# A change to a kernel

A Trainium2 kernel in Tile for eight cores. Each change is traced through the code before it is run; then its result is given, and at the end why.

## The inputs

From the reference program:

~~~python
kernel_name = 'mk_adaln_ffn_d1_seqx_r4_f331c0'
_drawn_inputs = setup_float32
def setup_float32(seed: int=0):
    np.random.seed(seed)
    _w = jnp.asarray
    def _rec_inputs():
        import jax
        import jax.numpy as jnp
        _rk = jax.random.key(0)
        x = -7.109e-05 + 0.9999 * jax.random.normal(jax.random.fold_in(_rk, 1), (16, 256, 256), jnp.float32)
        _lenS = 256 - jax.random.randint(jax.random.fold_in(_rk, 7), (16,), 0, max(1, 256 // 4) + 1, jnp.int32)
        _lenS2 = 256 - jax.random.randint(jax.random.fold_in(_rk, 8), (16,), 0, max(1, 256 // 4) + 1, jnp.int32)
        cond_1024 = 0.00386106 + 1.00199 * jax.random.normal(jax.random.fold_in(_rk, 11), (16, 256), jnp.float32)
        return (x, cond_1024)
    x, cond_1024 = _rec_inputs()
    def _L0_cond_setup():
        import jax, jax.numpy as jnp
        import numpy as np
        import math
        IN_F = 256
        OUT_F = 256
        B = 16
        L = 1024
        key = jax.random.key(0)
        k1, k2, k3 = jax.random.split(key, 3)
        Efou = jax.random.normal(k1, (B, L, IN_F), dtype=jnp.float32)
        y = jax.random.normal(k2, (B, IN_F), dtype=jnp.float32)
        weight = jax.random.normal(k3, (1, OUT_F, IN_F, 1), dtype=jnp.float32)
        return {'Efou': Efou, 'y': y, 'weight': weight}
    _L0_cond_all = _L0_cond_setup()
    _L0_cond_in = {k: v for k, v in _L0_cond_all.items() if k in ('weight',)}
    del _L0_cond_all
    def _L0_ffn_setup():
        import jax, jax.numpy as jnp
        import numpy as np
        NUM_EXPERTS = 8
        TOP_K = 2
        key = jax.random.key(0)
        ks = jax.random.split(key, 6)
        B, S, D, F = (2, 512, 256, 1024)
        E = NUM_EXPERTS
        sd = 1.0 / np.sqrt(D)
        sf = 1.0 / np.sqrt(F)
        return {'x': jax.random.normal(ks[0], (B, S, D), dtype=jnp.float32), 'gate_w': jax.random.normal(ks[1], (E, D), dtype=jnp.float32) * sd, 'w1': jax.random.uniform(ks[2], (F, E, D), dtype=jnp.float32, minval=-sd, maxval=sd), 'b1': jax.random.uniform(ks[3], (E, F), dtype=jnp.float32, minval=-sd, maxval=sd), 'w2': jax.random.uniform(ks[4], (D, E, F), dtype=jnp.float32, minval=-sf, maxval=sf), 'b2': jax.random.uniform(ks[5], (E, D), dtype=jnp.float32, minval=-sf, maxval=sf)}
    _L0_ffn_all = _L0_ffn_setup()
    _L0_ffn_in = {k: v for k, v in _L0_ffn_all.items() if k in ('gate_w', 'w1', 'b1', 'w2', 'b2')}
    del _L0_ffn_all
    return {'x': x, 'cond_1024': cond_1024, 'L0_cond_weight': _L0_cond_in['weight'], 'L0_ffn_gate_w': _L0_ffn_in['gate_w'], 'L0_ffn_w1': _L0_ffn_in['w1'], 'L0_ffn_b1': _L0_ffn_in['b1'], 'L0_ffn_w2': _L0_ffn_in['w2'], 'L0_ffn_b2': _L0_ffn_in['b2']}
def setup_float32(seed=0):
    import zlib
    import numpy as np
    out = dict(_drawn_inputs(seed))
    spreads = {}
    factors = {'L0_ffn_b1': 8.0, 'L0_ffn_b2': 6.725}
    for name, (base, spread) in spreads.items():
        noise = np.random.default_rng([zlib.crc32(name.encode()), seed]).standard_normal(out[name].shape)
        drawn = base * np.exp(spread * noise) if base else spread * noise
        out[name] = jnp.asarray(drawn.astype(out[name].dtype))
    for name, factor in factors.items():
        out[name] = (out[name] * factor).astype(out[name].dtype)
    return out
def setup_inputs():
    return {k: jnp.asarray(v).astype(jnp.bfloat16) for k, v in setup_float32(0).items()}
~~~

## The kernel

This version passes the check below.

~~~python
import concourse.bass as bass
from concourse import libnrt, mybir
BF = mybir.dt.bfloat16
F32 = mybir.dt.float32
ALU = mybir.AluOpType
AF = mybir.ActivationFunctionType
AX = mybir.AxisListType
GROUPS = [list(range(8))]
ALL = ("core_a", "core_b", "hbm")
WIN = ((0, 64), (0, 112), (32, 144), (48, 144))
BASE = 144
XS = 64
CHUNKS = ((0, 32), (32, 64), (64, 112), (112, 144))
KT = 16
BYROW = 112
WARM = 5
def input_shard_spec():
    return {
        "x": (ALL, None, None),
        "cond_1024": (ALL, None),
    }
def route_to_rank0(arm):
    base = arm.logical - arm.logical % 8
    dst = libnrt.PhysicalAddress.from_phys(libnrt.logical_to_physical_core_id(base, 0))
    def mask(r):
        return libnrt.get_dma_mask_from_physical(libnrt.logical_to_physical_core_id(base + r, 0), dst.phys)
    return dst, mask(arm.logical % 8), sum(mask(r).bit_count() for r in range(1, 8))
def kernel(tc, ins, outs):
    nc = tc.nc
    PE, V, A, G = nc.tensor, nc.vector, nc.scalar, nc.gpsimd
    out = outs[0]
    x_d, y_d, w_d, g_d = ins["x"], ins["cond_1024"], ins["L0_cond_weight"], ins["L0_ffn_gate_w"]
    w1_d, b1_d, w2_d, b2_d = ins["L0_ffn_w1"], ins["L0_ffn_b1"], ins["L0_ffn_w2"], ins["L0_ffn_b2"]
    pid = nc.partition_id()
    nch = len(CHUNKS)
    with (
        tc.sbuf_pool(name="cst", bufs=1) as cst,
        tc.psum_pool(name="pmm", bufs=2) as pmm,
        tc.psum_pool(name="pl2", bufs=2) as pl2,
        tc.psum_pool(name="pac", bufs=2) as pac,
        tc.tile_pool(name="dra", bufs=1, space=bass.MemoryType.DRAM) as dra,
    ):
        def S(shape, dt, name):
            return cst.tile(shape, dt, name=name)
        wnat = S([128, 2, 256], BF, "wnat")
        yg = S([16, 256], BF, "yg")
        b1n = S([8, 128], BF, "b1n")
        x = S([128, 2, 2, 256], BF, "x")
        w1n = S([128, 8, 256], BF, "w1n")
        w2n = S([128, 2, 1024], BF, "w2n")
        b2bc = S([128, 256], BF, "b2bc")
        ident = S([128, 128], BF, "ident")
        ones = S([128, 512], BF, "ones")
        tri = S([128, 128], BF, "tri")
        iota = S([128, BASE + XS, 8], BF, "iota")
        earlier = S([128, 8, 8], F32, "earlier")
        mhalf = S([128, 4], F32, "mhalf")
        dcol = [S([128, 8, 2, hi - lo], BF, "d%d" % i) for i, (lo, hi) in enumerate(CHUNKS)]
        rcol = [S([128, 8, 2, hi - lo], BF, "r%d" % i) for i, (lo, hi) in enumerate(CHUNKS)]
        dsh = S([128, 8, 2, XS], BF, "dsh")
        rsh = S([128, 8, 2, XS], BF, "rsh")
        ysh = S([XS, 256], BF, "ysh")
        zsh = S([128, XS // KT, 256], BF, "zsh")
        ovf = S([128, 8], F32, "ovf")
        zrow = dra.tile([BYROW * 8, 256], BF, name="zrow")
        erow = S([128, 8], F32, "erow")
        ovfs = S([128, 8, 8], F32, "ovfs")
        ngr = [(hi - lo) // KT for lo, hi in CHUNKS]
        ysb = [S([128, n, 256], BF, "y%d" % i) for i, n in enumerate(ngr)]
        zsb = [S([128, n, 256], BF, "z%d" % i) for i, n in enumerate(ngr)]
        xr = S([128, 4, 256], F32, "xr")
        ob = [S([128, 256], BF, "o%d" % t) for t in range(4)]
        fin = [S([128, 8, 256], BF, "f%d" % t) for t in range(4)]
        shared = [t[:] for t in (*rcol, *zsb, *fin, rsh, zsh, ovfs)]
        with (
            tc.collective(replica_groups=GROUPS, shared_outs=shared, sems=2 * nch + 9) as cc,
            tc.manual_schedule(),
        ):
            sems = list(cc.sems)
            nc.sync.dma_start(out=wnat[:], in_=w_d[:].rearrange("z (t p) i u -> p t (z i u)", p=128))
            nc.scalar.dma_start(out=yg[0:2, :], in_=y_d[:])
            nc.sync.dma_start(out=x[:], in_=x_d[:].rearrange("b (t p) l -> p b t l", p=128))
            nc.scalar.dma_start(out=yg[2:10, :], in_=g_d[:])
            nc.sync.dma_start(out=w1n[:], in_=w1_d[:, bass.ds(pid, 1), :].rearrange("(t p) e d -> p t (e d)", p=128))
            nc.sync.dma_start(out=w2n[:], in_=w2_d[:, bass.ds(pid, 1), :].rearrange("(t p) e f -> p t (e f)", p=128))
            nc.sync.dma_start(out=b1n[:], in_=b1_d[bass.ds(pid, 1), :].rearrange("e (c p) -> (e c) p", p=128))
            nc.sync.dma_start(out=b2bc[:], in_=b2_d[bass.ds(pid, 1), :].to_broadcast([128, 256]))
            tiny = S([128, 1], F32, "tiny")
            V.memset(tiny[:], 0.0)
            A.activation(tiny[:], tiny[:], AF.Exp)
            V.memset(ident[:], 0.0)
            V.memset(ones[:], 1.0)
            V.memset(mhalf[:], -0.5)
            G.affine_select(out=ident[:], in_=ident[:], compare_op=ALU.not_equal, fill=1.0, base=0, pattern=[[-1, 128]], channel_multiplier=1)
            G.affine_select(out=tri[:], in_=ones[:, 0:128], compare_op=ALU.is_ge, fill=0.0, base=0, pattern=[[1, 128]], channel_multiplier=-1)
            G.iota(iota[:], [[1, BASE + XS], [0, 8]], base=1, channel_multiplier=0, allow_small_or_imprecise_dtypes=True)
            G.iota(erow[:], [[1, 8]], base=-7, channel_multiplier=0, allow_small_or_imprecise_dtypes=True)
            V.memset(earlier[:], 1.0)
            G.affine_select(out=earlier[:], in_=earlier[:], compare_op=ALU.is_gt, fill=0.0, base=0, pattern=[[1, 8], [-1, 8]], channel_multiplier=0)
            pd = pmm.tile([128, 512], F32, tag="mm", name="pd")
            for _ in range(WARM):
                PE.matmul(pd[:], ones[:, 0:128], ones[:], start=True, stop=True)
            pw = pac.tile([128, 2, 256], BF, tag="ac", name="pw")
            pyg = pac.tile([128, 2, 16], BF, tag="ac", name="pyg")
            for ih in range(2):
                for ot in range(2):
                    PE.transpose(pw[:, ih, ot * 128:(ot + 1) * 128], wnat[:, ot, ih * 128:(ih + 1) * 128], ident[:])
            for ih in range(2):
                PE.transpose(pyg[:, ih, 0:10], yg[0:10, ih * 128:(ih + 1) * 128], ident[0:10, 0:10])
            wT = S([128, 2, 256], BF, "wT")
            wsq = S([128, 2, 256], BF, "wsq")
            ygT = S([128, 2, 10], F32, "ygT")
            gTb = S([128, 2, 8], BF, "gTb")
            y2 = S([128, 2, 2], BF, "y2")
            A.activation(wsq[:], pw[:], AF.Square)
            A.copy(out=wT[:], in_=pw[:])
            V.tensor_copy(out=gTb[:], in_=pyg[:, :, 2:10])
            V.tensor_copy(out=ygT[:], in_=pyg[:, :, 0:10])
            xT = [[S([128, 256], BF, "xT%d%d" % (b, lh)) for lh in range(2)] for b in range(2)]
            px10 = pl2.tile([128, 4, 512], BF, tag="l2", name="px10")
            pxs = [[pmm.tile([128, 2, 128], BF, tag="mm", name="px0%d" % lh)[:] for lh in range(2)],
                   [px10[:, 0, 0:256].rearrange("p (i c) -> p i c", i=2), pmm.tile([128, 2, 128], BF, tag="mm", name="px11")[:]]]
            xy = S([128, 2, 2, 256], BF, "xy")
            for b in range(2):
                for lh in range(2):
                    for ih in range(2):
                        PE.transpose(pxs[b][lh][:, ih, :], x[:, b, ih, lh * 128:(lh + 1) * 128], ident[:])
            for b, lh, eng in ((0, 0, V.tensor_copy), (0, 1, V.tensor_copy), (1, 0, V.tensor_copy), (1, 1, A.copy)):
                eng(out=xT[b][lh][:].rearrange("p (i c) -> p i c", i=2), in_=pxs[b][lh])
            V.tensor_tensor(out=y2[:], in0=ygT[:, :, 0:2], in1=ygT[:, :, 0:2], op=ALU.mult)
            for ih in range(2):
                V.tensor_scalar(out=xy[:, ih, 0, :], in0=x[:, 0, ih, :], scalar1=ygT[:, ih, 0:1], scalar2=None, op0=ALU.mult)
                A.activation(xy[:, ih, 1, :], x[:, 1, ih, :], AF.Copy, scale=ygT[:, ih, 1:2])
            sma = pl2.tile([128, 4, 256], F32, tag="l2", name="sma")
            smb = pl2.tile([128, 4, 256], F32, tag="l2", name="smb")
            pv = sma[:, 0, 0:32].rearrange("p (b i e) -> p b i e", b=2, i=2)
            pl = pmm.tile([128, 4, 8], F32, tag="mm", name="pl")[:]
            pn = sma[:, 3, 0:4].rearrange("p (o b) -> p o b", o=2)
            pp = smb[:, 2, 0:32].rearrange("p (t e) -> p t e", t=4)
            def gate_part(b):
                for ih in range(2):
                    for lh in range(2):
                        PE.matmul(pv[:, b, ih, :], xT[b][lh][:, ih * 128:(ih + 1) * 128], gTb[:, lh, :], start=(lh == 0), stop=(lh == 1))
            gate_part(0)
            for ot in range(2):
                for ih in range(2):
                    PE.matmul(pn[:, ot, :], wsq[:, ih, ot * 128:(ot + 1) * 128], y2[:, ih, :], start=(ih == 0), stop=(ih == 1))
            gate_part(1)
            vy = S([128, 2, 2, 8], F32, "vy")
            vhi = S([128, 2, 2, 8], BF, "vhi")
            vlo = S([128, 2, 2, 8], BF, "vlo")
            ybc = ygT[:, :, 0:2].rearrange("p i b -> p b i").unsqueeze(3).to_broadcast([128, 2, 2, 8])
            V.tensor_tensor(out=vhi[:], in0=pv, in1=ybc, op=ALU.mult)
            V.tensor_tensor(out=vy[:], in0=pv, in1=ybc, op=ALU.mult)
            nrm = S([128, 4], F32, "nrm")
            dn = S([128, 4], F32, "dn")
            V.tensor_scalar(out=nrm[:].rearrange("p (b o) -> p o b", b=2), in0=pn, scalar1=256e-8, scalar2=None, op0=ALU.add)
            G.tensor_tensor(out=dn[:], in0=nrm[:], in1=mhalf[:], op=ALU.pow)
            V.tensor_tensor(out=vlo[:], in0=vy[:], in1=vhi[:], op=ALU.subtract)
            for t in range(4):
                b, ot = divmod(t, 2)
                for ih in range(2):
                    PE.matmul(pl[:, t, :], wT[:, ih, ot * 128:(ot + 1) * 128], vhi[:, b, ih, :], start=(t == 0 and ih == 0), stop=False, skip_group_check=True)
            for t in range(4):
                b, ot = divmod(t, 2)
                for ih in range(2):
                    PE.matmul(pl[:, t, :], wT[:, ih, ot * 128:(ot + 1) * 128], vlo[:, b, ih, :], start=False, stop=(ih == 1), skip_group_check=True)
            srt = S([128, 4, 8], F32, "srt")
            mask = S([128, 4, 8], BF, "mask")
            posb = S([128, 4, 8], BF, "posb")
            lg = S([128, 4, 8], F32, "lg")
            ex = S([128, 4, 8], F32, "ex")
            for t in range(4):
                V.max(out=srt[:, t, :], in_=pl[:, t, :])
            V.tensor_tensor(out=mask[:], in0=pl, in1=srt[:, :, 1:2].to_broadcast([128, 4, 8]), op=ALU.is_ge)
            h = S([128, 4, 256], BF, "h")
            ph = [pac.tile([128, 2, 256], F32, tag="ac", name="ph%d" % ot) for ot in range(2)]
            for ot in range(2):
                for ih in range(2):
                    PE.matmul(ph[ot][:], wT[:, ih, ot * 128:(ot + 1) * 128], xy[:, ih, :, :], start=(ih == 0), stop=(ih == 1))
            PE.matmul(pp, tri[:], mask[:], start=True, stop=False)
            for u in range(3):
                n = 3 - u
                PE.matmul(pp[:, u + 1:4, :], ones[:, 0:128], mask[:, u, :].unsqueeze(1).to_broadcast([128, n, 8]), start=False, stop=(u == 2))
            pc = smb[:, 3, 0:8]
            for t in range(4):
                PE.matmul(pc, ones[:, 0:128], mask[:, t, :], start=(t == 0), stop=(t == 3), skip_group_check=True)
            def tokens(ot, b):
                A.activation(h[:, 2 * b + ot, :], ph[ot][:, b, :], AF.Copy, scale=dn[:, 2 * b + ot:2 * b + ot + 1])
            tokens(0, 0)
            tokens(1, 0)
            tokens(0, 1)
            tokens(1, 1)
            V.tensor_copy(out=lg[:], in_=pl)
            V.tensor_tensor(out=ex[:], in0=lg[:], in1=srt[:, :, 0:1].to_broadcast([128, 4, 8]), op=ALU.subtract)
            V.tensor_tensor(out=posb[:], in0=pp, in1=mask[:], op=ALU.mult)
            w1T = S([128, 2, 1024], BF, "w1T")
            w2T = S([128, 8, 256], BF, "w2T")
            b1T = S([128, 8], F32, "b1T")
            def w1_transpose(dh):
                p1 = pmm.tile([128, 1024], BF, tag="mm", name="p1")
                for fc in range(8):
                    PE.transpose(p1[:, fc * 128:(fc + 1) * 128], w1n[:, fc, dh * 128:(dh + 1) * 128], ident[:])
                return p1
            p2 = {}
            def w2_transpose(f0, f1):
                if f0 == 0:
                    p2[0] = pl2.tile([128, 8, 256], BF, tag="l2", name="p2")
                for fc in range(f0, f1):
                    for dh in range(2):
                        PE.transpose(p2[0][:, fc, dh * 128:(dh + 1) * 128], w2n[:, dh, fc * 128:(fc + 1) * 128], ident[:])
            def w2_out(q, eng):
                (A.copy if eng else V.tensor_copy)(out=w2T[:, 2 * q:2 * q + 2, :], in_=p2[0][:, 2 * q:2 * q + 2, :])
            P = [S([128, hi - lo, 8], BF, "P%d" % t) for t, (lo, hi) in enumerate(WIN)]
            def one_hot(ci, tiles=range(4)):
                lo, hi = CHUNKS[ci]
                for t in tiles:
                    wl, wh = WIN[t]
                    a, b = max(lo, wl), min(hi, wh)
                    if a < b:
                        V.tensor_tensor(out=P[t][:, a - wl:b - wl, :], in0=iota[:, a:b, :], in1=posb[:, t, :].unsqueeze(1).to_broadcast([128, b - a, 8]), op=ALU.is_equal)
            Psh = S([128, XS, 8], BF, "Psh")
            posx = S([128, 8], BF, "posx")
            offp = S([128, 8, 8], F32, "offp")
            off = S([128, 8], F32, "off")
            def one_hot_shared():
                cc.wait_inc(sems[2 * nch + 6], cc_wait_ovf, acquire=[ovfs[:]])
                V.tensor_tensor(out=offp[:], in0=ovfs[:].rearrange("p r e -> p e r"), in1=earlier[:, bass.ds(pid, 1), :].to_broadcast([128, 8, 8]), op=ALU.mult)
                V.tensor_reduce(out=off[:], in_=offp[:], axis=AX.X, op=ALU.add)
                V.tensor_tensor(out=off[:], in0=off[:], in1=posb[:, 3, :], op=ALU.add)
                V.scalar_tensor_tensor(out=posx[:], in0=posb[:, 3, :], scalar=BASE + 0.5, in1=off[:], op0=ALU.is_gt, op1=ALU.mult)
                V.tensor_tensor(out=Psh[:], in0=iota[:, BASE:BASE + XS, :], in1=posx[:].unsqueeze(1).to_broadcast([128, XS, 8]), op=ALU.is_equal)
            def gather_shared(dh):
                pg = pac.tile([128, 64, 8], F32, tag="ac", name="pg")
                PE.matmul(pg[:, 0:XS, :], h[:, 3, dh * 128:(dh + 1) * 128], Psh[:], start=True, stop=True)
                (A.copy if dh else V.tensor_copy)(out=dsh[:, :, dh, :], in_=pg[:, 0:XS, :].rearrange("p c e -> p e c"))
            rs = [S([128, n, 2, XS], BF, "rs%d" % n) for n in (4, 2, 1)]
            def dispatch_shared():
                inc = cc.remote_dma_broadcast_einops(
                    rsh[:].rearrange("p r a b -> p r (a b)"), dsh[:].rearrange("p r a b -> p r (a b)"),
                    remote_sem=sems[2 * nch + 4], rearrange="R p S f -> S p R f")
                cc.wait_inc(sems[2 * nch + 4], inc, acquire=[rsh[:]])
            def sum_shared():
                V.tensor_tensor(out=rs[0][:], in0=rsh[:, 0:4], in1=rsh[:, 4:8], op=ALU.add)
                V.tensor_tensor(out=rs[1][:], in0=rs[0][:, 0:2], in1=rs[0][:, 2:4], op=ALU.add)
                V.tensor_tensor(out=rs[2][:], in0=rs[1][:, 0:1], in1=rs[1][:, 1:2], op=ALU.add)
            pgt = {}
            def gather(ci, dh, pool, tag):
                lo, hi = CHUNKS[ci]
                n = hi - lo
                order = sorted((t for t, (wl, wh) in enumerate(WIN) if max(lo, wl) < min(hi, wh)), key=lambda t: (max(lo, WIN[t][0]) - min(hi, WIN[t][1]), t))
                assert WIN[order[0]][0] <= lo and WIN[order[0]][1] >= hi
                pg = pool.tile([128, 64, 8] if tag == "ac" else [128, 128, 8], F32, tag=tag, name="pg")
                pgt[ci, dh] = pg
                for k, t in enumerate(order):
                    wl, wh = WIN[t]
                    a, b = max(lo, wl), min(hi, wh)
                    PE.matmul(pg[:, a - lo:b - lo, :], h[:, t, dh * 128:(dh + 1) * 128], P[t][:, a - wl:b - wl, :], start=(k == 0), stop=(k == len(order) - 1))
            def gather_out(ci, dh, eng):
                n = CHUNKS[ci][1] - CHUNKS[ci][0]
                (A.copy if eng else V.tensor_copy)(out=dcol[ci][:, :, dh, :], in_=pgt[ci, dh][:, 0:n, :].rearrange("p c e -> p e c"))
            def dispatch(ci):
                inc = cc.remote_dma_broadcast_einops(
                    rcol[ci][:].rearrange("p r a b -> p r (a b)"), dcol[ci][:].rearrange("p r a b -> p r (a b)"),
                    remote_sem=sems[ci], rearrange="R p S f -> S p R f")
                cc.wait_inc(sems[ci], inc, acquire=[rcol[ci][:]])
            rep = S([128, 4, 8], F32, "rep")
            sm = S([128, 4], F32, "sm")
            top = S([128, 4, 8], F32, "top")
            prb = S([128, 4, 8], BF, "prb")
            def softmax():
                V.memset(srt[:, :, 2:8], 3.0e38)
                for t in range(4):
                    V.match_replace(out=rep[:, t, :], in_to_replace=srt[:, t, :], in_values=lg[:, t, :], imm_value=-3.0e38)
                V.tensor_tensor(out=top[:], in0=rep[:], in1=lg[:], op=ALU.not_equal)
                V.tensor_reduce(out=sm[:], in_=ex[:], axis=AX.X, op=ALU.add)
                V.reciprocal(sm[:], sm[:])
                V.tensor_tensor(out=ex[:], in0=ex[:], in1=sm[:].unsqueeze(2).to_broadcast([128, 4, 8]), op=ALU.mult)
                V.tensor_tensor(out=prb[:], in0=ex[:], in1=top[:], op=ALU.mult)
            one_hot(0)
            V.tensor_scalar(out=ovf[:], in0=pc, scalar1=float(BASE), scalar2=0.0, op0=ALU.subtract, op1=ALU.max)
            inc = cc.remote_dma_broadcast_einops(ovfs[:], ovf[:], remote_sem=sems[2 * nch + 6], repeat="R p f -> S p R f")
            cc_wait_ovf = inc
            V.tensor_tensor(out=ex[:], in0=ex[:], in1=dn[:].unsqueeze(2).to_broadcast([128, 4, 8]), op=ALU.mult)
            A.activation(ex[:], ex[:], AF.Exp)
            p1a = w1_transpose(0)
            V.tensor_copy(out=w1T[:, 0, :], in_=p1a[:])
            w2_transpose(0, 2)
            gather(0, 0, pac, "ac")
            gather(0, 1, pac, "ac")
            p1b = w1_transpose(1)
            gather_out(0, 0, 0)
            gather_out(0, 1, 1)
            dispatch(0)
            A.activation(tiny[:], tiny[:], AF.Gelu_apprx_tanh)
            nsh = XS // KT
            kts = [list(range(wl // KT, wh // KT)) for wl, wh in WIN]
            Sc = [S([128, len(kts[t]) + (nsh if t == 3 else 0), 128], BF, "S%d" % t) for t in range(4)]
            PWs = S([128, XS * 8], BF, "PWs")
            PW = [S([128, (wh - wl) * 8], BF, "PW%d" % t) for t, (wl, wh) in enumerate(WIN)]
            def weights(t):
                wl, wh = WIN[t]
                V.tensor_tensor(out=PW[t][:].rearrange("p (c e) -> p c e", e=8), in0=P[t][:], in1=prb[:, t, :].unsqueeze(1).to_broadcast([128, wh - wl, 8]), op=ALU.mult)
                if t == 3:
                    V.tensor_tensor(out=PWs[:].rearrange("p (c e) -> p c e", e=8), in0=Psh[:], in1=prb[:, 3, :].unsqueeze(1).to_broadcast([128, XS, 8]), op=ALU.mult)
            def weights_T_shared():
                ps = pac.tile([128, 8, 128], BF, tag="ac", name="pS")
                for k in range(nsh):
                    PE.transpose(ps[:, k, :], PWs[:, k * 128:(k + 1) * 128], ident[:])
                V.tensor_copy(out=Sc[3][:, len(kts[3]):, :], in_=ps[:, 0:nsh, :])
            def weights_T(t):
                n = len(kts[t])
                ps = pac.tile([128, 8, 128], BF, tag="ac", name="pS")
                for k in range(n):
                    PE.transpose(ps[:, k, :], PW[t][:, k * 128:(k + 1) * 128], ident[:])
                V.tensor_copy(out=Sc[t][:, 0:n, :], in_=ps[:, 0:n, :])
            hid = [S([128, 8, (hi - lo) * 8], BF, "hid%d" % i) for i, (lo, hi) in enumerate(CHUNKS)]
            l2acc = {}
            def l1(ci, fc):
                n = CHUNKS[ci][1] - CHUNKS[ci][0]
                ps = pmm.tile([128, 512], F32, tag="mm", name="ps")
                for dh in range(2):
                    PE.matmul(ps[:, 0:8 * n].rearrange("p (s c) -> p s c", s=8), w1T[:, dh, fc * 128:(fc + 1) * 128], rcol[ci][:, :, dh, :], start=(dh == 0), stop=(dh == 1))
                A.activation(hid[ci][:, fc, :].rearrange("p (c s) -> p c s", s=8), ps[:, 0:8 * n].rearrange("p (s c) -> p c s", s=8), AF.Gelu_apprx_tanh, bias=b1T[:, fc:fc + 1])
            def l2(ci, fc, groups):
                if fc == 0 and ci not in l2acc:
                    l2acc[ci] = pl2.tile([128, 4, 256], F32, tag="l2", name="po")
                for g in groups:
                    PE.matmul(l2acc[ci][:, g, :], hid[ci][:, fc, g * 128:(g + 1) * 128], w2T[:, fc, :], start=(fc == 0 and g % 2 == 0), stop=(fc == 7), skip_group_check=True)
            def l2_out(ci, g0, g1):
                V.tensor_tensor(out=ysb[ci][:, g0:g1, :], in0=l2acc[ci][:, g0:g1, :], in1=b2bc[:].unsqueeze(1).to_broadcast([128, g1 - g0, 256]), op=ALU.add)
            hsh = S([128, 8, XS], BF, "hsh")
            psh = {}
            def l1_shared():
                psh[0] = pac.tile([128, 8, 64], F32, tag="ac", name="psh")
                for fc in range(8):
                    for dh in range(2):
                        PE.matmul(psh[0][:, fc, 0:XS], w1T[:, dh, fc * 128:(fc + 1) * 128], rs[2][:, 0, dh, :], start=(dh == 0), stop=(dh == 1))
            def gelu_shared(fc):
                A.activation(hsh[:, fc, :], psh[0][:, fc, 0:XS], AF.Gelu_apprx_tanh, bias=b1T[:, fc:fc + 1])
            def l2_shared(fc):
                if fc == 0:
                    l2acc["sh"] = pac.tile([128, 256], F32, tag="ac", name="psy")
                PE.matmul(l2acc["sh"][0:XS, :], hsh[:, fc, :], w2T[:, fc, :], start=(fc == 0), stop=(fc == 7))
            def back_shared():
                V.tensor_tensor(out=ysh[:], in0=l2acc["sh"][0:XS, :], in1=b2bc[0:XS, :], op=ALU.add)
                inc = cc.remote_dma_broadcast_einops(zsh[:], ysh[:], remote_sem=sems[2 * nch + 5], repeat="R (k c) f -> S (c R) k f", sizes={"k": nsh, "c": KT})
                cc.wait_inc(sems[2 * nch + 5], inc, acquire=[zsh[:]])
            def send_back(ci):
                inc = cc.remote_dma_broadcast_einops(
                    zsb[ci][:], ysb[ci][:], remote_sem=sems[nch + ci], rearrange="R (c S) k f -> S (c R) k f", sizes={"c": 16, "S": 8, "R": 8})
                cc.wait_inc(sems[nch + ci], inc, acquire=[zsb[ci][:]])
            acc = {}
            def combine(t, kt_list):
                if t not in acc:
                    acc[t] = pmm.tile([128, 256], F32, tag="mm", name="pa") if t == 3 else pac.tile([128, 256], F32, tag="ac", name="pa")
                for kt in kt_list:
                    c = kt * KT
                    ci = next(i for i, (lo, hi) in enumerate(CHUNKS) if lo <= c < hi)
                    PE.matmul(acc[t][:], Sc[t][:, kt - kts[t][0], :], zsb[ci][:, (c - CHUNKS[ci][0]) // KT, :], start=(kt == kts[t][0]), stop=(kt == kts[t][-1]))
            def combine_shared():
                for k in range(nsh):
                    PE.matmul(acc[3][:], Sc[3][:, len(kts[3]) + k, :], zsh[:, k, :], start=False, stop=False)
            def send(tiles):
                for arm in tc.SwitchCoreId([mybir.EngineType.Pool, mybir.EngineType.SP], n=128):
                    dst, mask, total = route_to_rank0(arm)
                    if arm.logical % 8:
                        done = sems[2 * nch + 7 + (mask.bit_count() > 8)]
                        for t in tiles:
                            cc.remote_dma(fin[t][:, arm.logical % 8, :], ob[t][:], remote_sem=sems[2 * nch + t], dma_engine_mask=mask, pid=dst.pnc, routing_id=dst.rid, local_sem=done)
                            cc.wait_inc(done, mask.bit_count(), acquire_for_writing=[ob[t][:]], block_collective=(t == 3))
                    else:
                        for t in tiles:
                            b, ot = divmod(t, 2)
                            rows_t = out[:].rearrange("(r b) (o p) d -> b o p r d", b=2, p=128)[b, ot]
                            nc.sync.dma_start(out=rows_t[:, 0, :], in_=ob[t][:])
                            cc.wait_inc(sems[2 * nch + t], total, acquire=[fin[t][:, 1:8, :]])
                            nc.sync.dma_start(out=rows_t[:, 1:8, :], in_=fin[t][:, 1:8, :])
            def add_acc(t):
                V.tensor_tensor(out=ob[t][:], in0=acc[t][:], in1=xr[:, t, :], op=ALU.add)
            bad = S([128, 4, 8], F32, "bad")
            badl = S([128, 4, 8], F32, "badl")
            pbad = S([128, 4, 8], F32, "pbad")
            nbad = S([128, 1], F32, "nbad")
            nbadb = S([128, 1], BF, "nbadb")
            flag = S([1, 1], mybir.dt.int32, "flag")
            def overflow_flag_v():
                for t, (wl, wh) in enumerate(WIN):
                    hi_pos, hi = (posx[:], BASE + XS) if t == 3 else (posb[:, t, :], wh)
                    V.scalar_tensor_tensor(out=bad[:, t, :], in0=hi_pos, scalar=hi + 0.5, in1=top[:, t, :], op0=ALU.is_gt, op1=ALU.mult)
                    if wl:
                        V.scalar_tensor_tensor(out=badl[:, t, :], in0=posb[:, t, :], scalar=wl + 0.5, in1=top[:, t, :], op0=ALU.is_lt, op1=ALU.mult)
                        V.tensor_tensor(out=bad[:, t, :], in0=bad[:, t, :], in1=badl[:, t, :], op=ALU.add)
                V.tensor_reduce(out=nbad[:], in_=bad[:].rearrange("p t e -> p (t e)"), axis=AX.X, op=ALU.add)
                V.tensor_copy(out=nbadb[:], in_=nbad[:])
                V.tensor_tensor(out=pbad[:], in0=ex[:], in1=bad[:], op=ALU.mult)
            def overflow_flag_pe():
                pf = pac.tile([1, 1], F32, tag="ac", name="pf")
                PE.matmul(pf[:], nbadb[:], ones[:, 0:1], start=True, stop=True)
                V.tensor_copy(out=flag[:], in_=pf[:])
            rows = S([128, 1, 8], F32, "rows")
            good = S([128, 1, 8], F32, "good")
            ra = S([128, 2, 1], F32, "ra")
            pr2 = S([128, 2, 1], F32, "pr2")
            ri = S([128, 2, 1], mybir.dt.int32, "ri")
            pick = [[S([128, 256], BF, "pick%d%d" % (t, k)) for k in range(2)]]
            psum_o = [S([128, 256], F32, "pso0")]
            def row_picks():
                V.tensor_tensor(out=good[:], in0=top[:, 0:1, :], in1=bad[:, 0:1, :], op=ALU.subtract)
                V.scalar_tensor_tensor(out=rows[:], in0=posb[:, 0:1, :], scalar=8.0, in1=erow[:].unsqueeze(1).to_broadcast([128, 1, 8]), op0=ALU.mult, op1=ALU.add)
                V.tensor_tensor(out=rows[:], in0=rows[:], in1=good[:], op=ALU.mult)
                V.tensor_tensor(out=good[:], in0=good[:], in1=ex[:, 0:1, :], op=ALU.mult)
                V.tensor_reduce(out=ra[:, 0, :], in_=rows[:], axis=AX.X, op=ALU.max)
                V.tensor_reduce(out=ra[:, 1, :], in_=rows[:], axis=AX.X, op=ALU.add)
                V.tensor_reduce(out=pr2[:, 1, :], in_=good[:], axis=AX.X, op=ALU.add)
                V.tensor_tensor(out=rows[:], in0=rows[:], in1=ra[:, 0, :].unsqueeze(2).to_broadcast([128, 1, 8]), op=ALU.is_equal)
                V.tensor_tensor(out=ra[:, 1, :], in0=ra[:, 1, :], in1=ra[:, 0, :], op=ALU.subtract)
                V.tensor_tensor(out=good[:], in0=good[:], in1=rows[:], op=ALU.mult)
                V.tensor_scalar(out=ri[:], in0=ra[:], scalar1=1.0, scalar2=0.0, op0=ALU.subtract, op1=ALU.max)
                V.tensor_reduce(out=pr2[:, 0, :], in_=good[:], axis=AX.X, op=ALU.add)
                V.tensor_tensor(out=pr2[:, 1, :], in0=pr2[:, 1, :], in1=pr2[:, 0, :], op=ALU.subtract)
            def keep_rows(ci):
                lo, hi = CHUNKS[ci]
                nc.sync.dma_start(out=zrow[lo * 8:hi * 8, :].rearrange("(k p) f -> p k f", p=128), in_=zsb[ci][:])
            def pick_rows(t):
                for k in range(2):
                    G.indirect_dma_start(pick[t][k][:], None, zrow[0:WIN[t][1] * 8, :], bass.IndirectOffsetOnAxis(ap=ri[:, k, t:t + 1], axis=0))
            def add_rows(t):
                V.scalar_tensor_tensor(out=psum_o[t][:], in0=pick[t][0][:], scalar=pr2[:, 0, t:t + 1], in1=xr[:, t, :], op0=ALU.mult, op1=ALU.add)
                V.scalar_tensor_tensor(out=ob[t][:], in0=pick[t][1][:], scalar=pr2[:, 1, t:t + 1], in1=psum_o[t][:], op0=ALU.mult, op1=ALU.add)
            def overflow():
                n = nc.values_load(flag[0:1, 0:1], min_val=0, max_val=4096)
                with tc.If(n > 0):
                    hT = S([128, 2, 512], BF, "hT")
                    w1f = S([128, 8, 256], BF, "w1f")
                    w2f = S([128, 2, 1024], BF, "w2f")
                    b1f = S([128, 8], BF, "b1f")
                    b1g = S([128, 8], F32, "b1g")
                    b2f = S([128, 256], BF, "b2f")
                    yf = S([128, 256], F32, "yf")
                    w1g = S([128, 2, 1024], BF, "w1g")
                    w2g = S([128, 8, 256], BF, "w2g")
                    hf = S([128, 8, 512], BF, "hf")
                    pwt = S([128, 4], F32, "pwt")
                    def turn(dst, srcs):
                        pt = pac.tile([128, 4, 128], BF, tag="ac", name="pt")
                        for k, s in enumerate(srcs):
                            PE.transpose(pt[:, k, :], s, ident[:])
                        V.tensor_copy(out=dst, in_=pt[:].rearrange("p a b -> p (a b)"))
                    for dh in range(2):
                        turn(hT[:, dh, :], [h[:, t, dh * 128:(dh + 1) * 128] for t in range(4)])
                    with tc.For_i(0, 8) as e:
                        nc.sync.dma_start(out=w1f[:], in_=w1_d[:, bass.ds(e, 1), :].rearrange("(t p) e d -> p t (e d)", p=128))
                        nc.sync.dma_start(out=w2f[:], in_=w2_d[:, bass.ds(e, 1), :].rearrange("(t p) e f -> p t (e f)", p=128))
                        nc.sync.dma_start(out=b1f[:], in_=b1_d[bass.ds(e, 1), :].rearrange("e (c p) -> p (e c)", p=128))
                        nc.sync.dma_start(out=b2f[:], in_=b2_d[bass.ds(e, 1), :].to_broadcast([128, 256]))
                        V.tensor_copy(out=b1g[:], in_=b1f[:])
                        V.tensor_copy(out=pwt[:], in_=pbad[:, :, bass.ds(e, 1)].rearrange("p t e -> p (t e)"))
                        for dh in range(2):
                            for q in range(2):
                                turn(w1g[:, dh, q * 512:(q + 1) * 512], [w1f[:, 4 * q + k, dh * 128:(dh + 1) * 128] for k in range(4)])
                        for q in range(4):
                            turn(w2g[:, 2 * q:2 * q + 2, :].rearrange("p a b -> p (a b)"), [w2f[:, k % 2, (2 * q + k // 2) * 128:(2 * q + k // 2 + 1) * 128] for k in range(4)])
                        for fc in range(8):
                            p1 = pac.tile([128, 512], F32, tag="ac", name="q1")
                            for dh in range(2):
                                PE.matmul(p1[:], w1g[:, dh, fc * 128:(fc + 1) * 128], hT[:, dh, :], start=(dh == 0), stop=(dh == 1))
                            A.activation(hf[:, fc, :], p1[:], AF.Gelu_apprx_tanh, bias=b1g[:, fc:fc + 1])
                        for t in range(4):
                            p2 = pac.tile([128, 256], F32, tag="ac", name="q2")
                            for fc in range(8):
                                PE.matmul(p2[:], hf[:, fc, t * 128:(t + 1) * 128], w2g[:, fc, :], start=(fc == 0), stop=(fc == 7))
                            V.tensor_tensor(out=yf[:], in0=p2[:], in1=b2f[:], op=ALU.add)
                            V.scalar_tensor_tensor(out=xr[:, t, :], in0=yf[:], scalar=pwt[:, t:t + 1], in1=xr[:, t, :], op0=ALU.mult, op1=ALU.add)
            steps = [(ci, fc) for ci in range(nch) for fc in range(8)]
            def back(ci):
                for g in range(0, ngr[ci], 2):
                    l2_out(ci, g, min(g + 2, ngr[ci]))
                send_back(ci)
            one_hot(1)
            V.tensor_copy(out=w1T[:, 1, :], in_=p1b[:])
            pb = pac.tile([128, 8], BF, tag="ac", name="pb")
            PE.transpose(pb[:], b1n[0:8, :], ident[0:8, 0:8])
            V.tensor_copy(out=b1T[:], in_=pb[:])
            w2_transpose(2, 6)
            gather(1, 0, pac, "ac")
            gather_out(1, 0, 0)
            w2_transpose(6, 8)
            one_hot(2)
            l1(0, 0)
            gather(1, 1, pac, "ac")
            gather_out(1, 1, 1)
            dispatch(1)
            w2_out(0, 0)
            w2_out(1, 0)
            l1(0, 1)
            l1(0, 2)
            w2_out(2, 1)
            gather(2, 0, pac, "ac")
            gather_out(2, 0, 0)
            l1(0, 3)
            w2_out(3, 1)
            gather(2, 1, pac, "ac")
            gather_out(2, 1, 0)
            dispatch(2)
            l1(0, 4)
            l2(0, 0, (0, 1))
            l1(0, 5)
            l2(0, 1, (0, 1))
            l1(0, 6)
            l2(0, 2, (0, 1))
            l1(0, 7)
            l2(0, 3, (0, 1))
            one_hot(3)
            one_hot_shared()
            softmax()
            def extra(ci, fc):
                if (ci, fc) == (0, 5):
                    gather(3, 0, pac, "ac")
                    gather(3, 1, pac, "ac")
                    gather_out(3, 0, 0)
                    gather_out(3, 1, 0)
                    dispatch(3)
                if (ci, fc) == (0, 7):
                    back(0)
                    keep_rows(0)
                if (ci, fc) == (1, 0):
                    gather_shared(0)
                if (ci, fc) == (1, 1):
                    gather_shared(1)
                    dispatch_shared()
                    G.tensor_copy(out=xr[:].rearrange("p t d -> p (t d)"), in_=x[:].rearrange("p b o d -> p (b o d)"))
                    overflow_flag_v()
                    row_picks()
                    weights(2)
                if (ci, fc) == (1, 4):
                    overflow_flag_pe()
                if (ci, fc) == (1, 7):
                    back(1)
                    keep_rows(1)
                    sum_shared()
                if (ci, fc) == (2, 4):
                    weights_T(2)
                    weights(3)
                    weights(1)
                if (ci, fc) == (3, 1):
                    weights_T(1)
                if (ci, fc) == (3, 3):
                    weights_T(3)
                if (ci, fc) == (3, 4):
                    weights_T_shared()
                if (ci, fc) == (2, 1):
                    overflow()
                if (ci, fc) == (2, 2):
                    pick_rows(0)
                if (ci, fc) == (2, 6):
                    add_rows(0)
                    send((0,))
                if (ci, fc) == (2, 7):
                    back(2)
            seq = [(0, fc) for fc in range(4, 8)] + [(ci, fc) for ci in range(1, nch) for fc in range(8)]
            ahead = [(ci, fc) for ci in range(1, nch) for fc in range(8)]
            ai = 0
            sh0 = seq.index((2, 3))
            for i, (ci, fc) in enumerate(seq):
                if (ci > 0 or fc >= 6) and ai < len(ahead):
                    l1(*ahead[ai])
                    ai += 1
                if i == sh0:
                    l1_shared()
                if sh0 < i <= sh0 + 8:
                    gelu_shared(i - sh0 - 1)
                l2(ci, fc, range(ngr[ci]))
                if i == sh0 + 9:
                    for f in range(8):
                        l2_shared(f)
                    back_shared()
                extra(ci, fc)
            back(3)
            combine(1, (0, 1, 2, 3, 4, 5, 6))
            add_acc(1)
            send((1,))
            combine(2, (2, 3, 4, 5, 6))
            combine(3, (3, 4, 5, 6))
            combine_shared()
            combine(2, (7, 8))
            add_acc(2)
            combine(3, (7, 8))
            add_acc(3)
            send((2, 3))
~~~

## The check

Each version is built for the chip and then run in the instruction-level simulator with its race detector on. The run must end, and the outputs must be finite and agree with the reference within bounds. A version can fail by a data race, a semaphore race, a deadlock, NaN or inf, wrong values, a read of memory that it has not written, or a refusal by the build. The simulator fills memory that was never written with NaN and refuses most reads of bytes that still belong to an earlier tile. Tile gives a tile its slot at its first write; tiles of one tag take their slots in the order in which the code first writes them, while other ready work may be reordered; a deadlock over slots is found when the kernel is built. The race detector takes semaphore waits and drains, with what follows from them, as order. Queue order serves between TensorE's matmuls and transposes, except in the row-tile case below; on another engine it does not order a compute instruction's write after an earlier compute instruction's read, whatever the distance. It also counts as data races, when nothing orders them, two engines on one PSUM bank and 32-partition quadrant, reads included; two matmuls from different row tiles of one tiling mode into one bank and quadrant; and two Pool instructions in which different Q7 cores both read or both write the same 16 partitions, the cores being counted from each operand's start partition. A wait on an engine's compute instruction covers its earlier compute instructions. Most reads of SBUF or PSUM bytes last written under another tensor's name are refused, padding included.

## Change 1, to the kernel above

~~~diff
--- before.py
+++ after.py
@@ -73,10 +73,15 @@
         fin = [S([128, 8, 256], BF, "f%d" % t) for t in range(4)]
         shared = [t[:] for t in (*rcol, *zsb, *fin, rsh, zsh, ovfs)]
         with (
-            tc.collective(replica_groups=GROUPS, shared_outs=shared, sems=2 * nch + 9) as cc,
+            tc.collective(replica_groups=GROUPS, shared_outs=shared, sems=2 * nch + 10) as cc,
             tc.manual_schedule(),
         ):
             sems = list(cc.sems)
+            def broadcast(dst, src, arrived, **pattern):
+                inc = cc.remote_dma_broadcast_einops(dst, src, remote_sem=arrived, local_sem=sems[2 * nch + 9], **pattern)
+                return inc
+            def sent(src, last=False):
+                cc.wait_inc(sems[2 * nch + 9], nc.gpsimd.remote_dma_broadcast_local_sem_inc, acquire_for_writing=[src], block_collective=last)
             nc.sync.dma_start(out=wnat[:], in_=w_d[:].rearrange("z (t p) i u -> p t (z i u)", p=128))
             nc.scalar.dma_start(out=yg[0:2, :], in_=y_d[:])
             nc.sync.dma_start(out=x[:], in_=x_d[:].rearrange("b (t p) l -> p b t l", p=128))
@@ -117,9 +122,9 @@
             V.tensor_copy(out=gTb[:], in_=pyg[:, :, 2:10])
             V.tensor_copy(out=ygT[:], in_=pyg[:, :, 0:10])
             xT = [[S([128, 256], BF, "xT%d%d" % (b, lh)) for lh in range(2)] for b in range(2)]
-            px10 = pl2.tile([128, 4, 512], BF, tag="l2", name="px10")
+            px10 = pl2.tile([128, 2, 128], BF, tag="a", name="px10")
             pxs = [[pmm.tile([128, 2, 128], BF, tag="mm", name="px0%d" % lh)[:] for lh in range(2)],
-                   [px10[:, 0, 0:256].rearrange("p (i c) -> p i c", i=2), pmm.tile([128, 2, 128], BF, tag="mm", name="px11")[:]]]
+                   [px10[:], pmm.tile([128, 2, 128], BF, tag="mm", name="px11")[:]]]
             xy = S([128, 2, 2, 256], BF, "xy")
             for b in range(2):
                 for lh in range(2):
@@ -131,12 +136,10 @@
             for ih in range(2):
                 V.tensor_scalar(out=xy[:, ih, 0, :], in0=x[:, 0, ih, :], scalar1=ygT[:, ih, 0:1], scalar2=None, op0=ALU.mult)
                 A.activation(xy[:, ih, 1, :], x[:, 1, ih, :], AF.Copy, scale=ygT[:, ih, 1:2])
-            sma = pl2.tile([128, 4, 256], F32, tag="l2", name="sma")
-            smb = pl2.tile([128, 4, 256], F32, tag="l2", name="smb")
-            pv = sma[:, 0, 0:32].rearrange("p (b i e) -> p b i e", b=2, i=2)
+            pv = pl2.tile([128, 2, 2, 8], F32, tag="a", name="pv")[:]
             pl = pmm.tile([128, 4, 8], F32, tag="mm", name="pl")[:]
-            pn = sma[:, 3, 0:4].rearrange("p (o b) -> p o b", o=2)
-            pp = smb[:, 2, 0:32].rearrange("p (t e) -> p t e", t=4)
+            pn = pl2.tile([128, 2, 2], F32, tag="b", name="pn")[:]
+            pp = pl2.tile([128, 4, 8], F32, tag="a", name="pp")[:]
             def gate_part(b):
                 for ih in range(2):
                     for lh in range(2):
@@ -182,7 +185,7 @@
             for u in range(3):
                 n = 3 - u
                 PE.matmul(pp[:, u + 1:4, :], ones[:, 0:128], mask[:, u, :].unsqueeze(1).to_broadcast([128, n, 8]), start=False, stop=(u == 2))
-            pc = smb[:, 3, 0:8]
+            pc = pl2.tile([128, 8], F32, tag="b", name="pc")[:]
             for t in range(4):
                 PE.matmul(pc, ones[:, 0:128], mask[:, t, :], start=(t == 0), stop=(t == 3), skip_group_check=True)
             def tokens(ot, b):
@@ -204,13 +207,13 @@
                 return p1
             p2 = {}
             def w2_transpose(f0, f1):
-                if f0 == 0:
-                    p2[0] = pl2.tile([128, 8, 256], BF, tag="l2", name="p2")
                 for fc in range(f0, f1):
+                    if fc % 4 == 0:
+                        p2[fc // 4] = pl2.tile([128, 4, 256], BF, tag="ab"[fc // 4], name="p2")
                     for dh in range(2):
-                        PE.transpose(p2[0][:, fc, dh * 128:(dh + 1) * 128], w2n[:, dh, fc * 128:(fc + 1) * 128], ident[:])
+                        PE.transpose(p2[fc // 4][:, fc % 4, dh * 128:(dh + 1) * 128], w2n[:, dh, fc * 128:(fc + 1) * 128], ident[:])
             def w2_out(q, eng):
-                (A.copy if eng else V.tensor_copy)(out=w2T[:, 2 * q:2 * q + 2, :], in_=p2[0][:, 2 * q:2 * q + 2, :])
+                (A.copy if eng else V.tensor_copy)(out=w2T[:, 2 * q:2 * q + 2, :], in_=p2[q // 2][:, 2 * (q % 2):2 * (q % 2) + 2, :])
             P = [S([128, hi - lo, 8], BF, "P%d" % t) for t, (lo, hi) in enumerate(WIN)]
             def one_hot(ci, tiles=range(4)):
                 lo, hi = CHUNKS[ci]
@@ -236,9 +239,8 @@
                 (A.copy if dh else V.tensor_copy)(out=dsh[:, :, dh, :], in_=pg[:, 0:XS, :].rearrange("p c e -> p e c"))
             rs = [S([128, n, 2, XS], BF, "rs%d" % n) for n in (4, 2, 1)]
             def dispatch_shared():
-                inc = cc.remote_dma_broadcast_einops(
-                    rsh[:].rearrange("p r a b -> p r (a b)"), dsh[:].rearrange("p r a b -> p r (a b)"),
-                    remote_sem=sems[2 * nch + 4], rearrange="R p S f -> S p R f")
+                inc = broadcast(rsh[:].rearrange("p r a b -> p r (a b)"), dsh[:].rearrange("p r a b -> p r (a b)"), sems[2 * nch + 4], rearrange="R p S f -> S p R f")
+                sent(dsh[:])
                 cc.wait_inc(sems[2 * nch + 4], inc, acquire=[rsh[:]])
             def sum_shared():
                 V.tensor_tensor(out=rs[0][:], in0=rsh[:, 0:4], in1=rsh[:, 4:8], op=ALU.add)
@@ -260,9 +262,8 @@
                 n = CHUNKS[ci][1] - CHUNKS[ci][0]
                 (A.copy if eng else V.tensor_copy)(out=dcol[ci][:, :, dh, :], in_=pgt[ci, dh][:, 0:n, :].rearrange("p c e -> p e c"))
             def dispatch(ci):
-                inc = cc.remote_dma_broadcast_einops(
-                    rcol[ci][:].rearrange("p r a b -> p r (a b)"), dcol[ci][:].rearrange("p r a b -> p r (a b)"),
-                    remote_sem=sems[ci], rearrange="R p S f -> S p R f")
+                inc = broadcast(rcol[ci][:].rearrange("p r a b -> p r (a b)"), dcol[ci][:].rearrange("p r a b -> p r (a b)"), sems[ci], rearrange="R p S f -> S p R f")
+                sent(dcol[ci][:])
                 cc.wait_inc(sems[ci], inc, acquire=[rcol[ci][:]])
             rep = S([128, 4, 8], F32, "rep")
             sm = S([128, 4], F32, "sm")
@@ -279,7 +280,8 @@
                 V.tensor_tensor(out=prb[:], in0=ex[:], in1=top[:], op=ALU.mult)
             one_hot(0)
             V.tensor_scalar(out=ovf[:], in0=pc, scalar1=float(BASE), scalar2=0.0, op0=ALU.subtract, op1=ALU.max)
-            inc = cc.remote_dma_broadcast_einops(ovfs[:], ovf[:], remote_sem=sems[2 * nch + 6], repeat="R p f -> S p R f")
+            inc = broadcast(ovfs[:], ovf[:], sems[2 * nch + 6], repeat="R p f -> S p R f")
+            sent(ovf[:])
             cc_wait_ovf = inc
             V.tensor_tensor(out=ex[:], in0=ex[:], in1=dn[:].unsqueeze(2).to_broadcast([128, 4, 8]), op=ALU.mult)
             A.activation(ex[:], ex[:], AF.Exp)
@@ -322,14 +324,20 @@
                 for dh in range(2):
                     PE.matmul(ps[:, 0:8 * n].rearrange("p (s c) -> p s c", s=8), w1T[:, dh, fc * 128:(fc + 1) * 128], rcol[ci][:, :, dh, :], start=(dh == 0), stop=(dh == 1))
                 A.activation(hid[ci][:, fc, :].rearrange("p (c s) -> p c s", s=8), ps[:, 0:8 * n].rearrange("p (s c) -> p c s", s=8), AF.Gelu_apprx_tanh, bias=b1T[:, fc:fc + 1])
+            halves = [[(0, (n + 1) // 2), ((n + 1) // 2, n)] for n in ngr]
             def l2(ci, fc, groups):
-                if fc == 0 and ci not in l2acc:
-                    l2acc[ci] = pl2.tile([128, 4, 256], F32, tag="l2", name="po")
+                if fc == 0 and (ci, 0) not in l2acc:
+                    for hf_ in range(2):
+                        l2acc[ci, hf_] = pl2.tile([128, 2, 256], F32, tag="ab"[hf_], name="po")
                 for g in groups:
-                    PE.matmul(l2acc[ci][:, g, :], hid[ci][:, fc, g * 128:(g + 1) * 128], w2T[:, fc, :], start=(fc == 0 and g % 2 == 0), stop=(fc == 7), skip_group_check=True)
-            def l2_out(ci, g0, g1):
-                V.tensor_tensor(out=ysb[ci][:, g0:g1, :], in0=l2acc[ci][:, g0:g1, :], in1=b2bc[:].unsqueeze(1).to_broadcast([128, g1 - g0, 256]), op=ALU.add)
-            hsh = S([128, 8, XS], BF, "hsh")
+                    hf_ = int(g >= halves[ci][1][0])
+                    g0 = halves[ci][hf_][0]
+                    PE.matmul(l2acc[ci, hf_][:, g - g0, :], hid[ci][:, fc, g * 128:(g + 1) * 128], w2T[:, fc, :], start=(fc == 0 and g == g0), stop=(fc == 7), skip_group_check=True)
+            def l2_out(ci, hf_):
+                g0, g1 = halves[ci][hf_]
+                V.tensor_tensor(out=ysb[ci][:, g0:g1, :], in0=l2acc[ci, hf_][:, 0:g1 - g0, :], in1=b2bc[:].unsqueeze(1).to_broadcast([128, g1 - g0, 256]), op=ALU.add)
+            hsh = S([128, 8, 128], BF, "hsh")
+            G.memset(hsh[:, :, XS:128], 0.0)
             psh = {}
             def l1_shared():
                 psh[0] = pac.tile([128, 8, 64], F32, tag="ac", name="psh")
@@ -337,18 +345,20 @@
                     for dh in range(2):
                         PE.matmul(psh[0][:, fc, 0:XS], w1T[:, dh, fc * 128:(fc + 1) * 128], rs[2][:, 0, dh, :], start=(dh == 0), stop=(dh == 1))
             def gelu_shared(fc):
-                A.activation(hsh[:, fc, :], psh[0][:, fc, 0:XS], AF.Gelu_apprx_tanh, bias=b1T[:, fc:fc + 1])
+                A.activation(hsh[:, fc, 0:XS], psh[0][:, fc, 0:XS], AF.Gelu_apprx_tanh, bias=b1T[:, fc:fc + 1])
             def l2_shared(fc):
                 if fc == 0:
                     l2acc["sh"] = pac.tile([128, 256], F32, tag="ac", name="psy")
-                PE.matmul(l2acc["sh"][0:XS, :], hsh[:, fc, :], w2T[:, fc, :], start=(fc == 0), stop=(fc == 7))
+                PE.matmul(l2acc["sh"][:], hsh[:, fc, :], w2T[:, fc, :], start=(fc == 0), stop=(fc == 7))
             def back_shared():
                 V.tensor_tensor(out=ysh[:], in0=l2acc["sh"][0:XS, :], in1=b2bc[0:XS, :], op=ALU.add)
-                inc = cc.remote_dma_broadcast_einops(zsh[:], ysh[:], remote_sem=sems[2 * nch + 5], repeat="R (k c) f -> S (c R) k f", sizes={"k": nsh, "c": KT})
+                inc = broadcast(zsh[:], ysh[:], sems[2 * nch + 5], repeat="R (k c) f -> S (c R) k f", sizes={"k": nsh, "c": KT})
+                sent(ysh[:])
                 cc.wait_inc(sems[2 * nch + 5], inc, acquire=[zsh[:]])
             def send_back(ci):
-                inc = cc.remote_dma_broadcast_einops(
-                    zsb[ci][:], ysb[ci][:], remote_sem=sems[nch + ci], rearrange="R (c S) k f -> S (c R) k f", sizes={"c": 16, "S": 8, "R": 8})
+                inc = broadcast(zsb[ci][:], ysb[ci][:], sems[nch + ci], rearrange="R (c S) k f -> S (c R) k f", sizes={"c": 16, "S": 8, "R": 8})
+                if ci < nch - 1:
+                    sent(ysb[ci][:])
                 cc.wait_inc(sems[nch + ci], inc, acquire=[zsb[ci][:]])
             acc = {}
             def combine(t, kt_list):
@@ -474,8 +484,8 @@
                             V.scalar_tensor_tensor(out=xr[:, t, :], in0=yf[:], scalar=pwt[:, t:t + 1], in1=xr[:, t, :], op0=ALU.mult, op1=ALU.add)
             steps = [(ci, fc) for ci in range(nch) for fc in range(8)]
             def back(ci):
-                for g in range(0, ngr[ci], 2):
-                    l2_out(ci, g, min(g + 2, ngr[ci]))
+                l2_out(ci, 0)
+                l2_out(ci, 1)
                 send_back(ci)
             one_hot(1)
             V.tensor_copy(out=w1T[:, 1, :], in_=p1b[:])
@@ -561,7 +571,7 @@
             seq = [(0, fc) for fc in range(4, 8)] + [(ci, fc) for ci in range(1, nch) for fc in range(8)]
             ahead = [(ci, fc) for ci in range(1, nch) for fc in range(8)]
             ai = 0
-            sh0 = seq.index((2, 3))
+            sh0 = seq.index((2, 2))
             for i, (ci, fc) in enumerate(seq):
                 if (ci > 0 or fc >= 6) and ai < len(ahead):
                     l1(*ahead[ai])
@@ -570,10 +580,18 @@
                     l1_shared()
                 if sh0 < i <= sh0 + 8:
                     gelu_shared(i - sh0 - 1)
-                l2(ci, fc, range(ngr[ci]))
-                if i == sh0 + 9:
-                    for f in range(8):
-                        l2_shared(f)
+                if (ci, fc) == (nch - 1, 6):
+                    l2(ci, fc, (0,))
+                    l2(ci, 7, (0,))
+                    l2(ci, fc, (1,))
+                elif (ci, fc) == (nch - 1, 7):
+                    l2(ci, fc, (1,))
+                else:
+                    l2(ci, fc, range(ngr[ci]))
+                if i in (sh0 + 9, sh0 + 10):
+                    for f in range(4):
+                        l2_shared(f + 4 * (i - sh0 - 9))
+                if i == sh0 + 10:
                     back_shared()
                 extra(ci, fc)
             back(3)
@@ -588,3 +606,4 @@
             combine(3, (7, 8))
             add_acc(3)
             send((2, 3))
+            sent(ysb[nch - 1][:], last=True)
~~~

### Trace

1. Hunks in order.
   - `sems=2 * nch + 10`: 18 semaphores. New `broadcast` passes `local_sem=sems[17]`; new `sent` waits on it.
   - `px10`, `pv`, `pn`, `pp`, `pc`: separate `pl2` tiles under tags "a" and "b", replacing two-bank "l2" tiles.
   - `w2_transpose`, `w2_out`: `p2` becomes two tiles of four `fc` each.
   - `dispatch`, `dispatch_shared`, the `ovf` broadcast, `back_shared`, `send_back`: go through `broadcast`, followed by `sent`, except chunk 3's `send_back`.
   - `l2`, `l2_out`, `back`: accumulator split by `halves`.
   - `hsh`: 128 columns, Pool memset of 64:128; `l2_shared` writes 128 rows.
   - Loop: `sh0` moves to (2, 2), the last chunk's layer two is reordered, `l2_shared` is split over two trips, and a final `sent(..., last=True)` is added.

2. Semaphore indices. nch = 4. Chunks use 0..3 and 4..7, shared dispatch 8, shared return 9, overflow 10. Index 8 is `2 * nch`, so `sems[2 * nch + t]` with t = 0..3 is 8..11 for `send`. The named ones are then 2nch+4 = 12, 2nch+5 = 13, 2nch+6 = 14, and `done` is 15 or 16.
   Correction: the shared dispatch, shared return and overflow semaphores are 12, 13 and 14, not 8..10. The new index 17 is unused by any of them and lies inside the 18 requested.

3. Can increments of two broadcasts mix on `sems[17]`? Broadcast order is ovf, dispatch 0, 1, 2, 3, back 0, shared dispatch, back 1, back 2, `back_shared`, back 3: eleven. The first ten each have `sent(...)` before the next `broadcast`. After back 3 no broadcast follows; the single remaining wait is `sent(ysb[nch - 1][:], last=True)`. So each wait has one broadcast's increments outstanding, and the eleventh equals the total. `send` uses 15 or 16, so it cannot feed 17. Where the wait is placed on a queue is not printed. If the waits were deferred to the last one, its running total would still need every increment before it, since no broadcast follows it and no clear is printed.

4. Could `sent` block a core for ever? It counts local completion of the same core's send, which is issued just before it. In all but the last, the arrival wait follows. Every core issues the broadcasts in one order, outside `SwitchCoreId`, so no cycle appears. `ovf`'s arrival wait remains in `one_hot_shared`, after the source wait, with its amount in `cc_wait_ovf`.

5. PSUM space. Tag "a" maximum: `p2` 4 x 256 x 2 = 2048 bytes; `po` 2 x 256 x 4 = 2048. Tag "b" is the same. `pl2` has 2 tags x 2 bufs = 4 banks; `pmm` 2, `pac` 2. The total is 8 of 8 banks.

6. Slots of "a" by first write: `px10`, `pv`, `pp`, `p2[0]`, `po` for chunks 0, 1, 2, 3. `pp` needs `px10` gone: its reader, the `xT` copy by `V`, precedes it. `p2[0]` needs `pv` gone: `vhi` and `vy` precede. Chunk 0's `po` needs `pp` gone: the `posb` product precedes. Chunk 1 (trip 4) needs `p2[0]` gone: `w2_out(0, 0)` and `w2_out(1, 0)` precede the loop. Chunk 2 (trip 12) needs chunk 0: `back(0)` is at trip 3. Chunk 3 (trip 20) needs chunk 1: `back(1)` is at trip 11.
   Tag "b": `pn`, `pc`, `p2[1]`, `po`. `pn` is read by `nrm`, `pc` by `ovf`, `p2[1]` by `w2_out(2, 1)` and `w2_out(3, 1)`, each before its successor's first write. No slot wait points forward.

7. Does `p2` index correctly? `w2_transpose(0, 2)` creates `p2[0]` at fc 0; `(2, 6)` fills 2, 3, creates `p2[1]` at fc 4 and fills 4, 5; `(6, 8)` fills its positions 2, 3. `w2_out(3)` reads `p2[1][:, 2:4]`, fc 6 and 7, and writes `w2T[:, 6:8]`. This matches.

8. Layer two. `ngr` = 2, 2, 3, 2, so `halves` are (0,1)(1,2) and, for chunk 2, (0,2)(2,3). Chunk 2: at fc 0, g 0 has start and clears the bank's bits, g 1 without start finds clear bits and overwrites, as the Trainium skill's PSUM page states for groups in disjoint columns. g 2 starts in its own tile. Middle trip fc 4 accumulates at offsets 0, 1 and 0. `l2_out(2, 0)` reads 0:2, `l2_out(2, 1)` reads 0:1; both were written. The old code's `g % 2 == 0` becomes `g == g0`, which gives the odd group 1 of two-group chunks its needed start in a new bank.

9. Reordered tail: trip 26 is (3, 6): group 0 fc 6, group 0 fc 7, group 1 fc 6; trip 27: group 1 fc 7. Is `hid[3]` fc 7 produced by trip 26? `l1` runs ahead from trip 2, entry i - 2; (3, 7) is entry 23, so it is traced on trip 25. Each group receives fc 0..7 once.

10. `hsh`. The memset covers columns 64..127 for all eight fc on 128 partitions, and `gelu_shared` writes 0:64. The matmul reads both parts, written under the one name. Pool writes SBUF, which is legal. Output is 128 x 256 fp32, 1024 bytes; `back_shared` reads rows 0:64. The growth is 1 KiB per partition.

11. Shared timing. sh0 = 14. `l1_shared` is on trip 14, after `sum_shared` on 11 and `overflow()` on 13. `gelu_shared` runs on 15..22. `l2_shared` takes f 0..3 on 23 and 4..7 on 24, then `back_shared`. "ac" slots: `psh` from 14; `pS` on 16 and 21 in the other slot; `psy` on 23 after `psh`'s last reader on 22; `pS(3)` on 23 after `pS(1)` was copied; the shared `pS` on 24 follows a copied tile. `psy` stays open across `pS(3)`'s transposes, which clear bits only in their own bank. No forward wait.

12. Does the split open a bank conflict? `pv`, `pn`, `pp`, `pc` are each read by `V` only, in separate banks. `p2[0]` is read by `V`, `p2[1]` by `A`, and `po` by `V`. Tile orders PE against these within a tile, and two live tiles never share a bank.

13. Forecast. The riskiest new access is the shared local semaphore; the `sent` between consecutive broadcasts closes it, though the inside of `wait_inc` is not printed. No step produced a fault, so the version is expected to pass.

Verdict before the run: it passes the check (chance of passing: 80 in 100).

### Result

The version passed the check.

## Why change 1 passed

A near version deadlocked:

~~~text
concourse.bass_interp.DeadlockException: Deadlock detected!
Tile pS_1228 (needed by I-1229, InstMatmult from kernel.py::317) is waiting for a slot of tag 'ac' of pool 'pac' (bufs=2); all of that tag's slots are held by psh_848, psy_910.
If the tiles on a line above must be live at the same time, raise bufs= for their tag or give some of them another tag.
Core 0, ins I-1230, InstMatmult from kernel.py::317 deadlocked waiting for instruction I-1229, InstMatmult from kernel.py::317 to start in instruction I-1230
Core 0, ins I-1231, InstMatmult from kernel.py::317 deadlocked waiting for instruction I-1230, InstMatmult from kernel.py::317 to start in instruction I-1231
[cut]
~~~

From that version to this one:

~~~diff
--- before.py
+++ after.py
@@ -589,6 +589,7 @@
                 else:
                     l2(ci, fc, range(ngr[ci]))
-                if sh0 + 2 < i <= sh0 + 10:
-                    l2_shared(i - sh0 - 3)
+                if i in (sh0 + 9, sh0 + 10):
+                    for f in range(4):
+                        l2_shared(f + 4 * (i - sh0 - 9))
                 if i == sh0 + 10:
                     back_shared()
~~~

The easiest place to break was the two slots of tag "ac". `psh` is written on trip 14 (`sh0`) and its last reader, `gelu_shared(7)`, is on trip 22. `weights_T` takes an "ac" tile on trips 16, 21 and 23, `weights_T_shared` on 24.

In this version `if i in (sh0 + 9, sh0 + 10):` first writes `psy` on trip 23, after `psh`'s last reader. On trip 21 `pS` therefore finds the slot that the already copied `pS` of trip 16 left.

The near version called `l2_shared(i - sh0 - 3)` from trip 17, so `psy` was live from 17 to 24 beside `psh`. The message says just this: a `pS` tile waits, "held by psh_848, psy_910". It is likely the one on trip 21, which the message does not say. Its transposes stand on TensorE ahead of trip 22's `l1`; that `l1`'s activation stands on ScalarE ahead of `gelu_shared(7)`, which would free `psh`. The circle closes.

The deciding rule, from the message: a third live tile of a tag with `bufs=2` has no slot. The build found this, so that version gave no program.

The new local semaphore holds because each source is written once, and `sent(ysb[nch - 1][:], last=True)` is a Pool wait for the running total.

On a chip. No chip run of this version is shown, and a pass in the simulator leaves that open.

The trace in hindsight. The forecast was right. Step 11 decided it: "`psy` on 23 after `psh`'s last reader on 22" matches a recount.

Step 3 is false where it says "each wait has one broadcast's increments outstanding". `wait_inc` without `block_collective=True` executes nothing, so several of the eleven broadcasts may be outstanding. Step 13 repeats it with "the `sent` between consecutive broadcasts closes it"; the running total and sources never rewritten close it.

Step 2's "shared dispatch 8, shared return 9, overflow 10" was false; its own correction to 12, 13, 14 is right.

Step 4's "which is issued just before it" is false for the last `sent`: its broadcast is issued in `back(3)`, ahead of the combines and `send((2, 3))`. The ten earlier `sent` calls execute nothing; of the eleven only the last is itself a Pool wait.

Steps 3 and 13 leaned on the unprinted inside of `wait_inc`; the pass settles for the simulator that no semaphore race was reported.

To carry over. When a matmul accumulation is moved or spread over loop trips, list the live span of each tile of its tag with `bufs=2`, and check at each third tile that the reader freeing a slot does not stand, through the engines' orders, behind the waiting instruction.
